# Ordering the uses of PSUM bank 6 in the second attention's pipeline, with re-based semaphore counts in the FFN phases

A Trainium2 kernel in raw Bass, reviewed for correctness before it was run.

## The reference

~~~python
import numpy as np
import jax
import jax.numpy as jnp
def _softmax(x, axis=-1):
    return jax.nn.softmax(x, axis=axis)
def _gelu(x):
    return jax.nn.gelu(x, approximate=True)
def _silu(x):
    return jax.nn.silu(x)
def _sigmoid(x):
    return jax.nn.sigmoid(x)
def _layernorm(x, axis=-1, eps=1e-05):
    m = jnp.mean(x, axis=axis, keepdims=True)
    v = jnp.var(x, axis=axis, keepdims=True)
    return (x - m) / jnp.sqrt(v + eps)
def _scatter_add(tgt, idx, src, axis=0):
    return tgt.at[idx].add(src)
def _segment_sum(src, seg, n):
    return jax.ops.segment_sum(src, seg, n)
kernel_name = 'mk_hybrid_d1_jaxref_r8_b95f43'
def setup_inputs(seed: int=0):
    np.random.seed(seed)
    _w = jnp.asarray
    def _L0_attn_a_setup():
        import jax, jax.numpy as jnp
        import numpy as np
        H = 128
        NH = 32
        D = H // NH
        M = 2
        BMIN, BMAX = (0.85, 0.9995)
        EPS = 1e-06
        ROPE_BASE = 10000.0
        LN_EPS = 1e-05
        def _rope(u, cos, sin):
            half = D // 2
            u1, u2 = (u[..., :half], u[..., half:])
            return jnp.concatenate([u1 * cos - u2 * sin, u1 * sin + u2 * cos], axis=-1)
        def _forward(x, Wq, Wk, Wv, Wbeta, bbeta, Wmix, bmix, Wout, bout, ln_g, ln_b):
            b, t, _ = x.shape
            q = (x @ Wq.T).reshape(b, t, NH, D)
            k = (x @ Wk.T).reshape(b, t, NH, D)
            v = (x @ Wv.T).reshape(b, t, NH, D)
            half = D // 2
            inv_freq = 1.0 / ROPE_BASE ** (jnp.arange(half, dtype=jnp.float32) / half)
            freqs = jnp.arange(t, dtype=jnp.float32)[:, None] * inv_freq
            cos = jnp.cos(freqs)[None, :, None, :]
            sin = jnp.sin(freqs)[None, :, None, :]
            q = _rope(q, cos, sin)
            k = _rope(k, cos, sin)
            phi_q = jax.nn.elu(q) + 1.0
            phi_k = jax.nn.elu(k) + 1.0
            beta = jnp.clip(jax.nn.sigmoid((x @ Wbeta.T + bbeta).reshape(b, t, NH, M)), BMIN, BMAX)
            mix = jax.nn.softmax((x @ Wmix.T + bmix).reshape(b, t, NH, M), axis=-1)
            def step(carry, xs):
                S, K = carry
                pq, pk, vt, bt, mt = xs
                K = K * bt[..., None] + pk[:, :, None, :]
                S = S * bt[..., None, None] + pk[:, :, None, :, None] * vt[:, :, None, None, :]
                num = jnp.einsum('bhd,bhmdc->bhmc', pq, S)
                den = jnp.einsum('bhd,bhmd->bhm', pq, K) + EPS
                y = jnp.sum(num / den[..., None] * mt[..., None], axis=2)
                return ((S, K), y)
            S0 = jnp.zeros((b, NH, M, D, D), x.dtype)
            K0 = jnp.zeros((b, NH, M, D), x.dtype)
            tf = lambda a: jnp.moveaxis(a, 1, 0)
            _, ys = jax.lax.scan(step, (S0, K0), (tf(phi_q), tf(phi_k), tf(v), tf(beta), tf(mix)))
            y = jnp.moveaxis(ys, 0, 1).reshape(b, t, H) @ Wout.T + bout
            z = x + y
            mu = z.mean(-1, keepdims=True)
            var = ((z - mu) ** 2).mean(-1, keepdims=True)
            return (z - mu) / jnp.sqrt(var + LN_EPS) * ln_g + ln_b
        key = jax.random.key(seed)
        ks = jax.random.split(key, 8)
        b, t = (4, 128)
        x = jax.random.normal(ks[0], (b, t, H), jnp.float32)
        sc = (6.0 / (H + H)) ** 0.5
        Wq = jax.random.uniform(ks[1], (H, H), jnp.float32, -sc, sc)
        Wk = jax.random.uniform(ks[2], (H, H), jnp.float32, -sc, sc)
        Wv = jax.random.uniform(ks[3], (H, H), jnp.float32, -sc, sc)
        Wout = jax.random.uniform(ks[4], (H, H), jnp.float32, -sc, sc)
        bout = jnp.zeros((H,), jnp.float32)
        scb = (6.0 / (H + NH * M)) ** 0.5
        Wbeta = jax.random.uniform(ks[5], (NH * M, H), jnp.float32, -scb, scb)
        targets = jnp.linspace(BMIN, BMAX, M)
        bbeta = jnp.tile(jnp.log(targets / (1.0 - targets)), NH)
        Wmix = jnp.zeros((NH * M, H), jnp.float32)
        bmix = jnp.zeros((NH * M,), jnp.float32)
        ln_g = jnp.ones((H,), jnp.float32)
        ln_b = jnp.zeros((H,), jnp.float32)
        return dict(x=x, Wq=Wq, Wk=Wk, Wv=Wv, Wbeta=Wbeta, bbeta=bbeta, Wmix=Wmix, bmix=bmix, Wout=Wout, bout=bout, ln_g=ln_g, ln_b=ln_b)
    _L0_attn_a_in = _L0_attn_a_setup()
    def _L0_attn_b_setup():
        import math
        import jax, jax.numpy as jnp
        import numpy as np
        B, T, C = (2, 256, 128)
        HEADS = 16
        HD = C // HEADS
        def _rope_tables(seq_len, dim):
            pos = jnp.arange(seq_len, dtype=jnp.float32)
            freqs = 1.0 / 10000.0 ** (jnp.arange(0, dim, 2, dtype=jnp.float32) / dim)
            ang = pos[:, None] * freqs[None, :]
            return (jnp.sin(ang)[None, :, None, :], jnp.cos(ang)[None, :, None, :])
        def _apply_rope(t, sin, cos, dim):
            t1, t2 = (t[..., :dim // 2], t[..., dim // 2:])
            return jnp.concatenate([t1 * cos + t2 * sin, t1 * sin - t2 * cos], axis=-1)
        key = jax.random.key(seed)
        ks = jax.random.split(key, 5)
        s = 0.02
        return {'x': jax.random.normal(ks[0], (B, T, C), jnp.float32), 'Wq': jax.random.normal(ks[1], (C, C), jnp.float32) * s, 'bq': jnp.zeros((C,), jnp.float32), 'Wk': jax.random.normal(ks[2], (C, HD), jnp.float32) * s, 'bk': jnp.zeros((HD,), jnp.float32), 'Wv': jax.random.normal(ks[3], (C, HD), jnp.float32) * s, 'bv': jnp.zeros((HD,), jnp.float32), 'Wo': jax.random.normal(ks[4], (C, C), jnp.float32) * s, 'bo': jnp.zeros((C,), jnp.float32)}
    _L0_attn_b_in = _L0_attn_b_setup()
    def _L0_ffn_setup():
        import jax, jax.numpy as jnp
        import numpy as np
        NUM_EXPERTS = 8
        HIDDEN = 128
        FFN = 512
        BATCH = 2
        SEQ = 256
        key = jax.random.key(seed)
        k_x, k_g, k_u, k_d = jax.random.split(key, 4)
        scale_in = 1.0 / np.sqrt(HIDDEN)
        scale_mid = 1.0 / np.sqrt(FFN)
        return {'hidden_states': jax.random.normal(k_x, (BATCH, SEQ, HIDDEN), dtype=jnp.float32), 'Wg': jax.random.normal(k_g, (NUM_EXPERTS, HIDDEN, FFN), dtype=jnp.float32) * scale_in, 'Wu': jax.random.normal(k_u, (NUM_EXPERTS, HIDDEN, FFN), dtype=jnp.float32) * scale_in, 'Wd': jax.random.normal(k_d, (NUM_EXPERTS, FFN, HIDDEN), dtype=jnp.float32) * scale_mid}
    _L0_ffn_in = _L0_ffn_setup()
    _d = {'L0_attn_a_x': _L0_attn_a_in['x'], 'L0_attn_a_Wq': _L0_attn_a_in['Wq'], 'L0_attn_a_Wk': _L0_attn_a_in['Wk'], 'L0_attn_a_Wv': _L0_attn_a_in['Wv'], 'L0_attn_a_Wbeta': _L0_attn_a_in['Wbeta'], 'L0_attn_a_bbeta': _L0_attn_a_in['bbeta'], 'L0_attn_a_Wmix': _L0_attn_a_in['Wmix'], 'L0_attn_a_bmix': _L0_attn_a_in['bmix'], 'L0_attn_a_Wout': _L0_attn_a_in['Wout'], 'L0_attn_a_bout': _L0_attn_a_in['bout'], 'L0_attn_a_ln_g': _L0_attn_a_in['ln_g'], 'L0_attn_a_ln_b': _L0_attn_a_in['ln_b'], 'L0_attn_b_Wq': _L0_attn_b_in['Wq'], 'L0_attn_b_bq': _L0_attn_b_in['bq'], 'L0_attn_b_Wk': _L0_attn_b_in['Wk'], 'L0_attn_b_bk': _L0_attn_b_in['bk'], 'L0_attn_b_Wv': _L0_attn_b_in['Wv'], 'L0_attn_b_bv': _L0_attn_b_in['bv'], 'L0_attn_b_Wo': _L0_attn_b_in['Wo'], 'L0_attn_b_bo': _L0_attn_b_in['bo'], 'L0_ffn_Wg': _L0_ffn_in['Wg'], 'L0_ffn_Wu': _L0_ffn_in['Wu'], 'L0_ffn_Wd': _L0_ffn_in['Wd']}
    _x0 = _d['L0_attn_a_x']
    _d['L0_attn_a_x'] = jax.random.normal(jax.random.fold_in(jax.random.key(seed), 1), (16, 256, 128), dtype=_x0.dtype)
    del _x0
    return _d
def reference(L0_attn_a_x, L0_attn_a_Wq, L0_attn_a_Wk, L0_attn_a_Wv, L0_attn_a_Wbeta, L0_attn_a_bbeta, L0_attn_a_Wmix, L0_attn_a_bmix, L0_attn_a_Wout, L0_attn_a_bout, L0_attn_a_ln_g, L0_attn_a_ln_b, L0_attn_b_Wq, L0_attn_b_bq, L0_attn_b_Wk, L0_attn_b_bk, L0_attn_b_Wv, L0_attn_b_bv, L0_attn_b_Wo, L0_attn_b_bo, L0_ffn_Wg, L0_ffn_Wu, L0_ffn_Wd):
    def _L0_attn_a_ref(x, Wq, Wk, Wv, Wbeta, bbeta, Wmix, bmix, Wout, bout, ln_g, ln_b):
        import jax, jax.numpy as jnp
        import numpy as np
        H = 128
        NH = 32
        D = H // NH
        M = 2
        BMIN, BMAX = (0.85, 0.9995)
        EPS = 1e-06
        ROPE_BASE = 10000.0
        LN_EPS = 1e-05
        def _rope(u, cos, sin):
            half = D // 2
            u1, u2 = (u[..., :half], u[..., half:])
            return jnp.concatenate([u1 * cos - u2 * sin, u1 * sin + u2 * cos], axis=-1)
        def _forward(x, Wq, Wk, Wv, Wbeta, bbeta, Wmix, bmix, Wout, bout, ln_g, ln_b):
            b, t, _ = x.shape
            q = (x @ Wq.T).reshape(b, t, NH, D)
            k = (x @ Wk.T).reshape(b, t, NH, D)
            v = (x @ Wv.T).reshape(b, t, NH, D)
            half = D // 2
            inv_freq = 1.0 / ROPE_BASE ** (jnp.arange(half, dtype=jnp.float32) / half)
            freqs = jnp.arange(t, dtype=jnp.float32)[:, None] * inv_freq
            cos = jnp.cos(freqs)[None, :, None, :]
            sin = jnp.sin(freqs)[None, :, None, :]
            q = _rope(q, cos, sin)
            k = _rope(k, cos, sin)
            phi_q = jax.nn.elu(q) + 1.0
            phi_k = jax.nn.elu(k) + 1.0
            beta = jnp.clip(jax.nn.sigmoid((x @ Wbeta.T + bbeta).reshape(b, t, NH, M)), BMIN, BMAX)
            mix = jax.nn.softmax((x @ Wmix.T + bmix).reshape(b, t, NH, M), axis=-1)
            def step(carry, xs):
                S, K = carry
                pq, pk, vt, bt, mt = xs
                K = K * bt[..., None] + pk[:, :, None, :]
                S = S * bt[..., None, None] + pk[:, :, None, :, None] * vt[:, :, None, None, :]
                num = jnp.einsum('bhd,bhmdc->bhmc', pq, S)
                den = jnp.einsum('bhd,bhmd->bhm', pq, K) + EPS
                y = jnp.sum(num / den[..., None] * mt[..., None], axis=2)
                return ((S, K), y)
            S0 = jnp.zeros((b, NH, M, D, D), x.dtype)
            K0 = jnp.zeros((b, NH, M, D), x.dtype)
            tf = lambda a: jnp.moveaxis(a, 1, 0)
            _, ys = jax.lax.scan(step, (S0, K0), (tf(phi_q), tf(phi_k), tf(v), tf(beta), tf(mix)))
            y = jnp.moveaxis(ys, 0, 1).reshape(b, t, H) @ Wout.T + bout
            z = x + y
            mu = z.mean(-1, keepdims=True)
            var = ((z - mu) ** 2).mean(-1, keepdims=True)
            return (z - mu) / jnp.sqrt(var + LN_EPS) * ln_g + ln_b
        return _forward(x, Wq, Wk, Wv, Wbeta, bbeta, Wmix, bmix, Wout, bout, ln_g, ln_b)
    def _L0_attn_b_ref(x, Wq, bq, Wk, bk, Wv, bv, Wo, bo):
        import math
        import jax, jax.numpy as jnp
        import numpy as np
        B, T, C = (2, 256, 128)
        HEADS = 16
        HD = C // HEADS
        def _rope_tables(seq_len, dim):
            pos = jnp.arange(seq_len, dtype=jnp.float32)
            freqs = 1.0 / 10000.0 ** (jnp.arange(0, dim, 2, dtype=jnp.float32) / dim)
            ang = pos[:, None] * freqs[None, :]
            return (jnp.sin(ang)[None, :, None, :], jnp.cos(ang)[None, :, None, :])
        def _apply_rope(t, sin, cos, dim):
            t1, t2 = (t[..., :dim // 2], t[..., dim // 2:])
            return jnp.concatenate([t1 * cos + t2 * sin, t1 * sin - t2 * cos], axis=-1)
        Bx, Tx, Cx = x.shape
        q = (x @ Wq + bq).reshape(Bx, Tx, HEADS, HD)
        k = (x @ Wk + bk)[:, :, None, :]
        v = (x @ Wv + bv)[:, :, None, :]
        sin, cos = _rope_tables(Tx, HD)
        q = _apply_rope(q, sin, cos, HD)
        k = _apply_rope(k, sin, cos, HD)
        att = jnp.einsum('bthd,bThd->bhtT', q, k) / math.sqrt(HD)
        causal = jnp.triu(jnp.ones((Tx, Tx), bool), 1)
        att = jnp.where(causal, -jnp.inf, att)
        att = jax.nn.softmax(att, axis=-1)
        out = jnp.einsum('bhtT,bThd->bthd', att, v).reshape(Bx, Tx, Cx)
        return out @ Wo + bo
    def _L0_ffn_ref(hidden_states, Wg, Wu, Wd):
        import jax, jax.numpy as jnp
        import numpy as np
        NUM_EXPERTS = 8
        HIDDEN = 128
        FFN = 512
        BATCH = 2
        SEQ = 256
        B, S, H = hidden_states.shape
        x = hidden_states.reshape(-1, H)
        def expert_step(acc, w):
            wg, wu, wd = w
            h = jax.nn.silu(x @ wg) * (x @ wu)
            return (acc + h @ wd, None)
        acc, _ = jax.lax.scan(expert_step, jnp.zeros_like(x), (Wg, Wu, Wd))
        return acc.reshape(B, S, H)
    x = L0_attn_a_x
    x = x + _L0_attn_a_ref(_layernorm(x, axis=-1), L0_attn_a_Wq, L0_attn_a_Wk, L0_attn_a_Wv, L0_attn_a_Wbeta, L0_attn_a_bbeta, L0_attn_a_Wmix, L0_attn_a_bmix, L0_attn_a_Wout, L0_attn_a_bout, L0_attn_a_ln_g, L0_attn_a_ln_b)
    x = x + _L0_ffn_ref(_layernorm(x, axis=-1), L0_ffn_Wg, L0_ffn_Wu, L0_ffn_Wd)
    x = x + _L0_attn_b_ref(_layernorm(x, axis=-1), L0_attn_b_Wq, L0_attn_b_bq, L0_attn_b_Wk, L0_attn_b_bk, L0_attn_b_Wv, L0_attn_b_bv, L0_attn_b_Wo, L0_attn_b_bo)
    x = x + _L0_ffn_ref(_layernorm(x, axis=-1), L0_ffn_Wg, L0_ffn_Wu, L0_ffn_Wd)
    return x
_drawn_inputs = setup_inputs
def setup_inputs(seed=0):
    import zlib
    import numpy as np
    out = dict(_drawn_inputs(seed))
    spreads = {'L0_attn_a_Wmix': (0.0, 0.374),
     'L0_attn_a_bmix': (0.0, 2.0),
     'L0_attn_a_bout': (0.0, 0.1),
     'L0_attn_a_ln_g': (1.0, 0.2),
     'L0_attn_a_ln_b': (0.0, 0.1),
     'L0_attn_b_bq': (0.0, 0.8),
     'L0_attn_b_bk': (0.0, 0.8),
     'L0_attn_b_bv': (0.0, 0.8),
     'L0_attn_b_bo': (0.0, 0.1)}
    factors = {'L0_attn_a_Wbeta': 6.6,
     'L0_attn_b_Wq': 8.0,
     'L0_attn_b_Wk': 8.0,
     'L0_attn_b_Wv': 8.0,
     'L0_attn_b_Wo': 5.39}
    for name, (base, spread) in spreads.items():
        noise = np.random.default_rng([zlib.crc32(name.encode()), seed]).standard_normal(out[name].shape)
        drawn = base * np.exp(spread * noise) if base else spread * noise
        out[name] = jnp.asarray(drawn.astype(out[name].dtype))
    for name, factor in factors.items():
        out[name] = (out[name] * factor).astype(out[name].dtype)
    return out
~~~

## The kernel before

This version failed with a data race:

~~~text
PsumBankConflict: PSUM bank conflict (core 0): PE WRITE(bank6) and the earlier Activation READ(bank6) both use PSUM bank 2, partitions 0-31, and nothing orders them: the earlier instruction is Activation instruction #624 and engine PE is only synchronized with Activation instructions through #623. Two engines may not access one 2048-byte PSUM bank within the same 32-partition quadrant at the same time, reads included and whether or not their bytes overlap (here partitions 0-127 on Activation and 0-127 on PE): the bank is one single-ported RAM per partition and the hardware does not arbitrate. On trn2 the NEFF runs to completion and NRT reports TRAINIUM_NC_ERROR_TYPE_PSUM_COLLISION (NRT_EXEC_COMPLETED_WITH_ERR, code 1004), a colliding read can return corrupted data and a colliding Activation or DVE write is mostly dropped; measured for every pairing of a PE write, an Activation read or write and a DVE read or write in one block, clean across quadrants and across banks. Order the two with a semaphore wait, or put them on different banks. (neuron-cc's scheduler fences such pairs, in a pass concourse does not run; Tile serializes the accesses to each PSUM bank.)
Prior Instruction I-1378 : ACT Activation wait:S[norm_tp]>=18 out=[dt.float32r@ARENA_R_set+512:[[18432, 128], [1, 512]]] in=[dt.float32@bank6_set:[[512, 128], [1, 512]], 0, 1, 0] func=ActivationFunctionType.Copy  update:S[norm_hi]++1
[cut]
~~~

Parts that the change does not touch are left out, as marked.

~~~python
from contextlib import ExitStack
from types import SimpleNamespace
import numpy as np
import concourse.bass as bass
from concourse import mybir
F32 = mybir.dt.float32
F32R = mybir.dt.float32r
BF16 = mybir.dt.bfloat16
ALU = mybir.AluOpType
ACT = mybir.ActivationFunctionType
AX = mybir.AxisListType
P = 128
NSEQ, SEQ, C = 16, 256, 128
TOK = 512
SUB = TOK // P
NT = NSEQ * SEQ // TOK
SPT = TOK // SEQ
HA, DA, MA = 32, 4, 2
HB, DB = 16, 8
NE, FFN = 8, 512
FC = FFN // P
LN_EPS = 1e-5
DEN_EPS = 1e-6
BMIN, BMAX = 0.85, 0.9995
NG, NJ = 4, 4
RG = 32
MASKED = -1e30
def constants():
# ... lines 29 to 49 left out
    for j in range(NJ):
        hi = np.zeros((P, P), np.float32)
        lo = np.zeros((P, P), np.float32)
        for g in range(NG):
            for x in range(DB):
                src = (NJ * g + j) * DB + x
                hi[src, RG * g + x] = hi[src, RG * g + DB + x] = lo[src, RG * g + 2 * DB + x] = 1
        c[f"qhi_{j}"], c[f"qlo_{j}"] = hi, lo
    hi = np.zeros((P, P), np.float32)
    lo = np.zeros((P, P), np.float32)
    for g in range(NG):
        for x in range(DB):
            hi[x, RG * g + x] = hi[x, RG * g + 2 * DB + x] = lo[x, RG * g + DB + x] = 1
    c["khi"], c["klo"] = hi, lo
    ones = np.zeros((P, P), np.float32)
    for g in range(NG):
# ... lines 66 to 72 left out
_C = constants()
# ... lines 74 to 77 left out
CWIDTH = _at
# ... lines 79 to 85 left out
def after(eng, sem, n):
    if not (isinstance(n, int) and n <= 0):
        eng.wait_ge(sem, n)
def run_steps(eng, step):
# ... lines 90 to 96 left out
def program(nc, a_x, a_Wq, a_Wk, a_Wv, a_Wbeta, a_bbeta, a_Wmix, a_bmix, a_Wout, a_bout, a_ln_g, a_ln_b,
            b_Wq, b_bq, b_Wk, b_bk, b_Wv, b_bv, b_Wo, b_bo, f_Wg, f_Wu, f_Wd, consts, out):
    ctx = ExitStack()
    with ctx:
        def sb(name, shape, dt=F32):
            return ctx.enter_context(nc.sbuf_tensor(name, shape, dt))
        def sem(name):
            return ctx.enter_context(nc.semaphore(name))
# ... lines 105 to 112 left out
        single = {i: ctx.enter_context(nc.psum_tensor(f"bank{i}", [P, 512], F32)) for i in (0, 1, 6, 7)}
        pair = [ctx.enter_context(nc.psum_tensor(f"pair{i}", [P, 2, 512], F32)) for i in range(2)]
        bank = [single[i][:, :] if i in single else pair[i // 2 - 1][:, i % 2, :] for i in range(8)]
        X = sb("X", [P, NT, SUB, C])
        CST = sb("CST", [P, CWIDTH])
# ... lines 118 to 121 left out
        SELR = sb("SELR", [P, 2 * NJ + 4, P], F32R)
        MASKB = sb("MASKB", [P, 3, P], BF16)
        ONES = sb("ONES", [P, P])
        ONESR = sb("ONESR", [1, TOK], F32R)
        HALF = sb("HALF", [P, SUB])
        WOUT = sb("WOUT", [P, C])
        WBH = sb("WBH", [P, 4, P], F32R)
        WBL = sb("WBL", [P, 4, P], F32R)
        WVH = sb("WVH", [P, DB], F32R)
        WVL = sb("WVL", [P, DB], F32R)
        WOB = sb("WOB", [P, C])
        BROW = sb("BROW", [1, 2 * C + DB])
        GB = sb("GB", [P, 2, C])
        BQK = sb("BQK", [P, 4])
        BBETA = sb("BBETA", [P, MA])
        BMIX = sb("BMIX", [P, MA])
        BMIXD = sb("BMIXD", [P, 2])
        XN = sb("XN", [P, 2, SUB, C])
        ST = sb("ST", [P, 2, SUB, 6])
        MV = sb("MV", [P, 2, SUB, 2])
        VE = sb("VE", [P, 2, SUB])
        RSTD = sb("RSTD", [P, 2, SUB])
# ... lines 144 to 147 left out
        ARENA = sb("ARENA", [P, 20224])
        ARENA_R = sb("ARENA_R", [P, 18432], F32R)
# ... lines 150 to 159 left out
        WRAW = take(6, P)
        WT = take(6, P)
        LA = take(12, P)
        WB = take(4, P)
        WQB, WKB, WVB = take(C), take(DB), take(DB)
        rewind()
        S = take(MA, 5, TOK)
        KV = take(5, TOK)
        R1 = take(2, TOK)
        R2 = take(2, TOK)
        U = take(2, TOK)
        EX = take(2, TOK)
        PQ = take(2, TOK)
        TB = take(MA, TOK)
        BETA = take(MA, TOK)
        MIX = take(2, SEQ)
        DP, RC, WGT = take(SEQ), take(SEQ), take(SEQ)
        RS = take(MA, TOK)
        AY = take(MA, TOK)
        Y = take(2, TOK)
        Z = take(SUB, C)
        ZN = take(SUB, C)
        XH = take(2, TOK, dt=F32R)
        XL = take(2, TOK, dt=F32R)
        LAH = take(12, P, dt=F32R)
        LAL = take(12, P, dt=F32R)
# ... lines 186 to 188 left out
        QK = take(2, TOK)
        PT = take(2, HB * SEQ + HB * P)
        OB = take(2, 2, C)
        OT = take(2, 2 * C)
        VA = take(2, SUB, DB + 1)
        NM = take(2, 2, HB)
        RO = take(2, HB)
        take(2, TOK, dt=F32R), take(2, TOK, dt=F32R)
        QKH = take(2, TOK, dt=F32R)
        QKL = take(2, TOK, dt=F32R)
        QST = take(2, NJ, TOK, dt=F32R)
        KST = take(2, TOK, dt=F32R)
        NMP = take(2, 2, NJ, P, dt=F32R)
        Q2 = take(2, NJ, SEQ, dt=F32R)
        rewind()
        YACC = take(NT, TOK)
        WS = take(2, 3, FFN)
        SG = take(2, TOK)
        HF = take(FC, TOK)
        YS = take(2, TOK)
        XTH = take(NT, TOK, dt=F32R)
        XTL = take(NT, TOK, dt=F32R)
        WH = take(2, 3, FFN, dt=F32R)
        WL = take(2, 3, FFN, dt=F32R)
        HH = take(FC, TOK, dt=F32R)
        HL = take(FC, TOK, dt=F32R)
        ld = sems("ld", "x0 x1 x consts wa wb bias")
        pr = sems("prep", "wt wtc la lah lal ones selr wb wbh wbl wout bmix nmp vone")
        PROJ = ["k", "ks", "q", "qs", "b0", "b1", "mx", "v0", "v1", "v2", "v3"]
        PBANK = {n: 1 + i % 3 for i, n in enumerate(PROJ)}
        a_ready = {n: sem(f"a_{n}_ready") for n in PROJ}
        a_used = {n: sem(f"a_{n}_used") for n in PROJ}
        A = sems("a", "u_k u_q ex_k ex_q re_k re_q phi_k phi_q clip scaled beta scan prod0 prod1 num den dp rc wgt rep "
                      "rs ay y z zsum st2 mv2 ve2 rstd2 zn zg zb done")
        NORM = "st mv ve rstd xn tp hi lo"
        norm_sems = sems("norm", NORM)
        def norm_of(phase, **more):
            return SimpleNamespace(**vars(norm_sems), base=phase * NT, **more)
        n_a, n_b = norm_of(0), norm_of(2)
        BPROJ = ["q", "qs", "k", "ks"]
        b_ready = {n: sem(f"b_{n}_ready") for n in BPROJ}
        b_used = {n: sem(f"b_{n}_used") for n in BPROJ}
        B = sems("b", "u_q u_k hi lo v_ready v_used st_ready st_used kst_ready kst_used row_ready row_used nmh nml "
                      "q2_ready q2_used t_ready t_used pv ro o ot otc out done")
        f = [norm_of(2 * i + 1, **vars(sems(f"f{i}", "wload0 wload1 wh wl gate up sil mul hh hl d acc ys back done zero")))
             for i in range(2)]
        stored = sem("stored")
        carried = sem("carried")
        def carry(eng):
            eng.sem_inc(carried, 1)
        x_tok = a_x.rearrange("b t c -> (b t) c").rearrange("(n s p) c -> p n s c", n=NT, p=P)
        o_tok = out.rearrange("b t c -> (b t) c").rearrange("(n s p) c -> p n s c", n=NT, p=P)
# ... lines 241 to 255 left out
        def norm_stats(v, s, t):
            n = s.base + t.n
            after(v, s.mv, SUB * (n - 1))
            for i in range(SUB):
# ... lines 260 to 266 left out
        def norm_rstd(g, s, t):
            n = s.base + t.n
            after(g, s.mv, SUB * (n + 1))
            after(g, s.rstd, n - 1)
# ... lines 271 to 275 left out
        def norm_apply(v, s, t):
            n = s.base + t.n
            after(v, s.rstd, n + 1)
            after(v, s.tp, n - 1)
# ... lines 280 to 282 left out
        def norm_turn(pe, s, t, dst):
            n = s.base + t.n
            after(pe, s.xn, SUB * (n + 1))
            for i in range(SUB):
                m = pe.transpose(dst[:, i * P:(i + 1) * P], XN[:, t.p, i, :], ident)
            m.then_inc(s.tp, 1)
        def norm_hi(act, s, t, src, hi):
            after(act, s.tp, s.base + t.n + 1)
            act.activation(hi, src, ACT.Copy).then_inc(s.hi, 1)
        def norm_lo(v, s, t, src, hi, lo):
            after(v, s.hi, s.base + t.n + 1)
            v.tensor_tensor(lo, src, hi.bitcast(F32), ALU.subtract).then_inc(s.lo, 1)
        BIAS_LOADS = 2 * DA + 5 + 1 + 3 * 2 * HB
        ffn_starts = ((A.done, NT), (B.done, NSEQ))
        @block.sync
        def _(sp):
# ... lines 299 to 321 left out
            for h in range(HB):
                for lo in (0, half):
                    dst = slice(h * DB + lo, h * DB + lo + half)
                    src = slice(h * DB + half - lo, h * DB + 2 * half - lo)
                    sp.dma_start(BQK[dst, 1:2], col(b_bq)[src]).then_inc(ld.bias, 16)
                    sp.dma_start(BQK[dst, 2:3], col(b_bk)[lo:lo + half]).then_inc(ld.bias, 16)
                    sp.dma_start(BQK[dst, 3:4], col(b_bk)[half - lo:2 * half - lo]).then_inc(ld.bias, 16)
            for i in range(2):
                s = f[i]
                wload = (s.wload0, s.wload1)
                sp.wait_ge(*ffn_starts[i])
                def load(x, u):
# ... lines 334 to 336 left out
                    sp.dma_start(WS[:, u, 1, :], f_Wu[x]).then_inc(wload[u], 16)
                    sp.dma_start(WS[:, u, 2, :].rearrange("p (k c) -> p k c", k=FC),
                                 f_Wd[x].rearrange("(k p) c -> p k c", p=P)).then_inc(wload[u], 16)
                load(0, 0)
                load(1, 1)
                with sp.Fori(1, NE // 2) as h:
                    load(2 * h, 0)
                    load(2 * h + 1, 1)
# ... lines 345 to 348 left out
        def ffn_pool(g, i):
# ... lines 350 to 353 left out
            def split(h, u):
                x = 2 * h + u
                g.wait_ge((s.wload0, s.wload1)[u], 48 * (h + 1))
                if not isinstance(x, int):
                    g.wait_ge(s.d, FC + FC * NT * (x - 1))
                carry(g)
                g.tensor_copy(WH[:, u, :, :], WS[:, u, :, :]).then_inc(s.wh, 1)
# ... lines 361 to 364 left out
            split(0, 1)
            with g.Fori(1, NE // 2) as h:
                split(h, 0)
                split(h, 1)
        @block.gpsimd
        def _(g):
# ... lines 371 to 461 left out
                    g.tensor_tensor(RSTD2[:, :], VE2[:, :], HALF[:, :], ALU.pow).then_inc(A.rstd2, 1)
                    after(g, A.zn, SUB * (old.n + 1))
                    g.tensor_tensor(ZN[:, :, :], ZN[:, :, :], spread(GB[:, 0, :], SUB), ALU.mult).then_inc(A.zg, 1)
                    after(g, A.zg, old.n + 1)
                    g.tensor_tensor(ZN[:, :, :], ZN[:, :, :], spread(GB[:, 1, :], SUB), ALU.add).then_inc(A.zb, 1)
                    after(g, A.zb, old.n + 1)
                    g.tensor_tensor(X[:, old.n, :, :], X[:, old.n, :, :], ZN[:, :, :], ALU.add).then_inc(A.done, 1)
                if t.real():
                    after(g, A.scan, 2 * 5 * (t.n + 1))
                    after(g, A.phi_q, t.n + 1)
                    g.tensor_tensor(S[:, 1, :, :], S[:, 1, :, :], spread(PQ[:, t.p, :], 5),
                                    ALU.mult).then_inc(A.prod1, 1)
            g.wait_ge(ld.bias, 16 * BIAS_LOADS)
            run_steps(g, step)
            ffn_pool(g, 0)
            g.wait_ge(f[0].done, NT)
            g.memset(VA[:, :, :, DB], 1.0).then_inc(pr.vone, 1)
            for k in range(2):
                g.tensor_scalar(NMP[:, k, :, :, :].rearrange("p a j r -> p (a j r)"), CST[:, 0:2 * NJ * P], 0.0, None,
                                ALU.mult).then_inc(pr.nmp, 1)
            def step_b(t):
                nxt = t + 1
                if nxt.real():
                    norm_rstd(g, n_b, nxt)
                    for k, name in enumerate("qk"):
                        after(g, b_used[name], nxt.n + 1)
                        after(g, b_used[name + "s"], nxt.n + 1)
                        after(g, B.hi, 2 * nxt.n)
                        after(g, B.lo, 2 * nxt.n)
                        g.tensor_tensor(QK[:, k, :], B1[:, k, :], B2[:, k, :],
                                        ALU.add).then_inc(B.u_q if k == 0 else B.u_k, 1)
            run_steps(g, step_b)
            ffn_pool(g, 1)
        def ffn_act(act, i):
            s = f[i]
            act.wait_ge(*ffn_starts[i])
            def norm(t):
                norm_hi(act, s, t, bank[6 + t.p], XTH[:, t.n, :])
            pairs(act, norm)
            act.sem_inc(s.sil, 1)
            def hi(m, k):
                act.wait_ge(s.mul, m * FC + k + 2)
                act.activation(HH[:, k, :], HF[:, k, :], ACT.Copy).then_inc(s.hh, 1)
            def tile(m):
                for k in range(FC):
                    act.wait_ge(s.gate, m * FC + k + 1)
                    act.wait_ge(s.mul, m * FC + k)
                    act.activation(SG[:, k % 2, :], bank[k % 2], ACT.Silu).then_inc(s.sil, 1)
                    if k >= 1:
                        hi(m, k - 1)
                hi(m, FC - 1)
            with act.Fori(0, NE * NT // 2) as h:
                tile(2 * h)
                tile(2 * h + 1)
            def stage(t):
                after(act, s.acc, 1 + NT * NE)
                after(act, s.back, t.n - 1)
                act.activation(YS[:, t.p, :], YACC[:, t.n, :], ACT.Copy).then_inc(s.ys, 1)
            pairs(act, stage)
        @block.scalar
        def _(act):
            for k in range(6):
                w = P if k in (0, 1, 2, 5) else HA * MA
                act.wait_ge(pr.wt, k + 1)
                act.activation(WT[:, k, 0:w], bank[k][:, 0:w], ACT.Copy).then_inc(pr.wtc, 1)
            act.wait_ge(ld.bias, 16 * BIAS_LOADS)
            act.wait_ge(ld.consts, 16)
            act.activation(BBETA[:, :], BBETA[:, :], ACT.Copy, scale=0.5).then_inc(pr.bmix, 1)
            def step(t):
                nxt, old = t + 1, t + -1
                if t.real():
                    for k, name in enumerate("kq"):
                        u, ex, re, phi = ((A.u_k, A.ex_k, A.re_k, A.phi_k), (A.u_q, A.ex_q, A.re_q, A.phi_q))[k]
                        act.wait_ge(u, t.n + 1)
                        after(act, phi, t.n)
                        act.activation(EX[:, k, :], U[:, k, :], ACT.Exp).then_inc(ex, 1)
                        act.wait_ge(ex, t.n + 1)
                        act.activation(U[:, k, :], U[:, k, :], ACT.Relu).then_inc(re, 1)
                    for m in range(MA):
                        act.wait_ge(a_ready[f"b{m}"], t.n + 1)
                        after(act, A.scaled, t.n)
                        act.activation(TB[:, m, :], bank[PBANK[f"b{m}"]], ACT.Tanh, bias=BBETA[:, m:m + 1],
                                       scale=0.5).then_inc(a_used[f"b{m}"], 1)
                    act.wait_ge(a_ready["mx"], t.n + 1)
                    after(act, A.wgt, t.n - 1)
                    act.activation(MIX[:, t.p, :], bank[PBANK["mx"]][:, 0:SEQ], ACT.Tanh, bias=BMIXD[:, 1:2],
                                   scale=0.5).then_inc(a_used["mx"], 1)
                if old.real():
                    for m in range(MA):
                        act.wait_ge(A.rep, 2 * old.n + m + 1)
                        after(act, A.ay, 2 * old.n)
                        act.activation(RS[:, m, :], bank[7], ACT.Copy).then_inc(A.rs, 1)
                if nxt.real():
                    after(act, a_ready["v3"], nxt.n - 1)
                    norm_hi(act, n_a, nxt, bank[0], XH[:, nxt.p, :])
# ... lines 557 to 576 left out
                    after(act, B.pv, o - 1)
                    for k in range(6):
                        act.wait_ge(B.t_ready, 6 * o + k + 1)
                        act.activation(PT[:, ob, k * 2 * TOK:(k + 1) * 2 * TOK].rearrange("p (a b) -> p a b", a=2),
                                       pair[k % 2][:, :, :], ACT.Exp, scale=DB ** -0.5).then_inc(B.t_used, 1)
            def step_b(t):
                nxt = t + 1
                for b in range(SPT):
                    n = t.n * SPT + b if isinstance(t.n, int) else None
                    slot(t, b, n is None or 0 <= n - 1 < NSEQ, n is None or 0 <= n - 2 < NSEQ)
                    if b == 0 and nxt.real():
                        after(act, B.v_ready, nxt.n - 1)
                        norm_hi(act, n_b, nxt, bank[6], XH[:, nxt.p, :])
                    if b == 1 and nxt.real():
                        for k in range(2):
                            act.wait_ge((B.u_q, B.u_k)[k], nxt.n + 1)
                            after(act, B.kst_ready, nxt.n)
                            act.activation(QKH[:, k, :], QK[:, k, :], ACT.Copy).then_inc(B.hi, 1)
                        for j in range(NJ):
                            act.wait_ge(B.st_ready, NJ * nxt.n + j + 1)
                            after(act, B.q2_ready, 4 * (nxt.n - 1))
                            after(act, B.row_ready, 24 * (nxt.n - 1))
                            act.activation(QST[:, nxt.p, j, :], bank[6], ACT.Copy).then_inc(B.st_used, 1)
                        act.wait_ge(B.kst_ready, nxt.n + 1)
                        after(act, B.t_ready, 12 * (nxt.n - 1))
                        act.activation(KST[:, nxt.p, :], bank[6], ACT.Copy).then_inc(B.kst_used, 1)
            act.wait_ge(f[0].done, NT)
            run_steps(act, step_b)
            ffn_act(act, 1)
        def ffn_pe(pe, i):
            s = f[i]
            pe.wait_ge(*ffn_starts[i])
            def norm(t):
                after(pe, s.lo, s.base + t.n - 1)
                norm_turn(pe, s, t, bank[6 + t.p])
            pairs(pe, norm)
            pe.sem_inc(s.d, FC)
            def gate_up(m, t, u, k):
                cols = slice(k * P, (k + 1) * P)
                pe.wait_ge(s.sil, m * FC + k)
                split_product(pe, bank[k % 2], WH[:, u, 0, cols], WL[:, u, 0, cols],
                              XTH[:, t, :], XTL[:, t, :]).then_inc(s.gate, 1)
                pe.wait_ge(s.mul, m * FC + k)
                split_product(pe, bank[2 + k % 2], WH[:, u, 1, cols], WL[:, u, 1, cols],
                              XTH[:, t, :], XTL[:, t, :]).then_inc(s.up, 1)
            def down(m, u, p, k):
                cols = slice(k * P, (k + 1) * P)
                if k == 0:
                    pe.wait_ge(s.acc, m)
                pe.wait_ge(s.hl, m * FC + k + 1)
                split_product(pe, bank[4 + p], WH[:, u, 2, cols], WL[:, u, 2, cols], HH[:, k, :], HL[:, k, :],
                              start=(k == 0), stop=(k == FC - 1)).then_inc(s.d, 1)
            def tile(m, t, u, p, before):
                gate_up(m, t, u, 0)
                if before is not None:
                    down(m - 1, before, 1 - p, 2)
                gate_up(m, t, u, 1)
                if before is not None:
                    down(m - 1, before, 1 - p, 3)
                gate_up(m, t, u, 2)
                down(m, u, p, 0)
                gate_up(m, t, u, 3)
                down(m, u, p, 1)
            pe.wait_ge(s.lo, s.base + NT)
            with pe.Fori(0, NE // 2) as e:
                for u in range(2):
                    first = (2 * e + u) * NT
                    pe.wait_ge(s.wl, 2 * e + u + 1)
                    tile(first, 0, u, 0, None if u == 0 else 0)
                    tile(first + 1, 1, u, 1, u)
                    with pe.Fori(1, NT // 2) as h:
                        tile(first + 2 * h, 2 * h, u, 0, u)
                        tile(first + 2 * h + 1, 2 * h + 1, u, 1, u)
                last = (2 * e + 2) * NT - 1
                down(last, 1, 1, 2)
                down(last, 1, 1, 3)
            def back(t):
                after(pe, s.ys, t.n + 1)
                after(pe, s.done, t.n - 1)
                for k in range(SUB):
                    m = pe.transpose(bank[6 + t.p][:, k * P:(k + 1) * P], YS[:, t.p, k * P:(k + 1) * P], ident)
                m.then_inc(s.back, 1)
            pairs(pe, back)
        @block.tensor
        def _(pe):
            pe.wait_ge(ld.consts, 16)
            pe.wait_ge(ld.wa, 96)
            for k in range(6):
# ... lines 665 to 687 left out
            def step(t):
                nxt, old = t + 1, t + -1
                if t.real():
                    pe.wait_ge(n_a.lo, t.n + 1)
                    project(t, PROJ[:7], last_use)
                if old.real():
# ... lines 694 to 724 left out
                if nxt.real():
                    after(pe, n_a.lo, nxt.n)
                    norm_turn(pe, n_a, nxt, bank[0])
            pe.wait_ge(pr.lal, 1)
# ... lines 729 to 733 left out
            SQ, SL, SK, SKL, SKONE, SID = 0, NJ, 2 * NJ, 2 * NJ + 1, 2 * NJ + 2, 2 * NJ + 3
# ... lines 735 to 772 left out
                    else:
                        m = pe.matmul(r3(bk, NJ), MASKB[:, 2, :], spread(MASKB[:, 1, :], NJ), start=False, stop=True,
                                      skip_group_check=True)
                m.then_inc(B.t_ready, 1)
            def turn_out(n, b):
                pe.wait_ge(B.o, n + 1)
                for a in range(2):
                    m = pe.transpose(bank[7][:, a * P:(a + 1) * P], OB[:, b, a, :], ident)
                m.then_inc(B.ot, 1)
            def project_out(n, b):
                pe.wait_ge(B.otc, n + 1)
                for a in range(2):
                    dst = bank[7][:, a * P:(a + 1) * P]
                    pe.matmul(dst, OT[:, b, a * P:(a + 1) * P], WOB[:, :], start=True, stop=False)
                    m = pe.matmul(dst, ONES[0:1, :], BROW[:, C:2 * C], start=False, stop=True)
                m.then_inc(B.out, 1)
            def stack2(o, p, ob):
                pe.wait_ge(B.nml, 2 * (o + 1))
                for h in range(2):
                    pe.wait_ge(B.q2_used, 2 * o + h) if not (isinstance(o, int) and 2 * o + h <= 0) else None
                    seq = slice(ob * SEQ, (ob + 1) * SEQ)
                    for x in range(2):
                        j = 2 * h + x
                        dst = bank[6][:, x * SEQ:(x + 1) * SEQ]
                        pe.matmul(dst, SELR[:, SID, :], QST[:, p, j, seq], start=True, stop=False)
                        for a in range(2):
                            m = pe.matmul(dst[:, a * P:(a + 1) * P], NMP[:, ob, a, j, :], SELR[:, SID, :],
                                          start=False, stop=(a == 1))
                    m.then_inc(B.q2_ready, 1)
            def step_b(t):
                nxt = t + 1
                fixed = isinstance(t.n, int)
                for b in range(SPT):
                    n = t.n * SPT + b
                    here = t.real()
                    has1 = not fixed or 0 <= n - 1 < NSEQ
                    has2 = not fixed or 0 <= n - 2 < NSEQ
                    ob, op = 1 - b, (t.p if b == 1 else 1 - t.p)
                    if has1:
                        stack2(n - 1, op, ob)
                    if has2:
                        turn_out(n - 2, b)
                    for k in range(12):
                        if here:
                            if k == 0 and b == 0:
                                pe.wait_ge(B.st_used, NJ * (t.n + 1))
                                pe.wait_ge(B.kst_used, t.n + 1)
                            rows(t, b, k)
                        if has1 and k % 2 == 1:
                            if k == 1:
                                pe.wait_ge(B.q2_used, 2 * n)
                            cols(n - 1, op, ob, k // 2)
                        if k == 5 and has2:
                            project_out(n - 2, b)
                    if b == 0 and nxt.real():
                        norm_turn(pe, n_b, nxt, bank[6])
                    if b == 1 and nxt.real():
                        pe.wait_ge(n_b.lo, n_b.base + nxt.n + 1)
                        for k, name in enumerate(BPROJ):
                            if k:
                                pe.wait_ge(b_used[BPROJ[k - 1]], nxt.n + 1)
                            split_product(pe, bank[6], WBH[:, k, :], WBL[:, k, :], XH[:, nxt.p, :],
                                          XL[:, nxt.p, :]).then_inc(b_ready[name], 1)
                        pe.wait_ge(b_used[BPROJ[-1]], nxt.n + 1)
                        for k in range(SUB):
                            dst = bank[6][:, k * DB:(k + 1) * DB]
                            c = slice(k * P, (k + 1) * P)
                            pe.matmul(dst, XH[:, nxt.p, c], WVH[:, :], start=True, stop=False)
                            pe.matmul(dst, XL[:, nxt.p, c], WVH[:, :], start=False, stop=False)
                            pe.matmul(dst, XH[:, nxt.p, c], WVL[:, :], start=False, stop=False)
                            m = pe.matmul(dst, ONES[0:1, :], BROW[:, 2 * C:], start=False, stop=True)
                        m.then_inc(B.v_ready, 1)
                        pe.wait_ge(B.v_used, nxt.n + 1)
                        for j in range(NJ):
                            if j == 0:
                                pe.wait_ge(B.hi, 2 * (nxt.n + 1))
                                pe.wait_ge(B.lo, 2 * (nxt.n + 1))
                            else:
                                pe.wait_ge(B.st_used, NJ * nxt.n + j)
                            pe.matmul(bank[6], SELR[:, SQ + j, :], QKH[:, 0, :], start=True, stop=False)
                            pe.matmul(bank[6], SELR[:, SL + j, :], QKL[:, 0, :], start=False,
                                      stop=True).then_inc(B.st_ready, 1)
                        pe.wait_ge(B.st_used, NJ * (nxt.n + 1))
                        pe.matmul(bank[6], SELR[:, SK, :], QKH[:, 1, :], start=True, stop=False)
                        pe.matmul(bank[6], SELR[:, SKL, :], QKL[:, 1, :], start=False, stop=False)
                        pe.matmul(bank[6], SELR[0:1, SKONE, :], ONESR[:, :], start=False,
                                  stop=True).then_inc(B.kst_ready, 1)
                    if has1:
                        pe.wait_ge(B.t_used, 6 * n)
                        values_wait = t.n + 1 if b == 1 else t.n
                        after(pe, B.v_used, values_wait)
                        do_values(n - 1, op, ob)
            def do_values(o, p, ob):
                after(pe, B.done, o)
                acc = bank[7][:, 0:2 * HB * (DB + 1)].rearrange("p (a h c) -> p a h c", a=2, h=HB)
                lo = PT[:, ob, 0:HB * SEQ].rearrange("p (y z x j t) -> p y z x j t", y=2, z=2, x=2, j=2)
                hi = PT[:, ob, HB * SEQ:].rearrange("p (h t) -> p h t", h=HB)
                for h in range(HB):
                    g, j = h // NJ, h % NJ
                    at_lo = lo[:, g // 2, j // 2, g % 2, j % 2, :]
                    pe.matmul(acc[:, 0, h, :], at_lo[:, 0:P], VA[:, p, 2 * ob, :], start=True, stop=True)
                    pe.matmul(acc[:, 1, h, :], at_lo[:, P:SEQ], VA[:, p, 2 * ob, :], start=True, stop=False)
                    m = pe.matmul(acc[:, 1, h, :], hi[:, h, :], VA[:, p, 2 * ob + 1, :], start=False, stop=True)
                m.then_inc(B.pv, 1)
            pe.wait_ge(f[0].done, NT)
            pe.wait_ge(pr.selr, 2 * NJ + 4 + 3 + SUB)
            pe.wait_ge(pr.wbl, 2)
            pe.wait_ge(pr.nmp, 2)
            pe.wait_ge(pr.vone, 1)
            run_steps(pe, step_b)
            ffn_pe(pe, 1)
        def ffn_dve(v, i):
            s = f[i]
            v.wait_ge(*ffn_starts[i])
            def norm(t):
                norm_stats(v, s, t)
                norm_apply(v, s, t)
                norm_lo(v, s, t, bank[6 + t.p], XTH[:, t.n, :], XTL[:, t.n, :])
            pairs(v, norm)
            v.sem_inc(s.mul, 1)
            v.sem_inc(s.acc, 1)
            v.wait_ge(s.zero, 1)
            def mul(m, k):
                v.wait_ge(s.up, m * FC + k + 1)
                v.wait_ge(s.sil, m * FC + k + 2)
                v.wait_ge(s.d, m * FC + k + 1)
                v.tensor_tensor(HF[:, k, :], SG[:, k % 2, :], bank[2 + k % 2], ALU.mult).then_inc(s.mul, 1)
            def lo(m, k):
                v.wait_ge(s.hh, m * FC + k + 1)
                v.tensor_tensor(HL[:, k, :], HF[:, k, :], HH[:, k, :].bitcast(F32), ALU.subtract).then_inc(s.hl, 1)
            def add(m, t, p):
                v.wait_ge(s.d, (m + 2) * FC)
                v.tensor_tensor(YACC[:, t, :], YACC[:, t, :], bank[4 + p], ALU.add).then_inc(s.acc, 1)
            def tile(m, p, before):
                mul(m, 0)
                mul(m, 1)
                lo(m, 0)
                if before is not None:
                    add(m - 1, before, 1 - p)
                mul(m, 2)
                lo(m, 1)
                mul(m, 3)
                lo(m, 2)
                lo(m, 3)
            with v.Fori(0, NE // 2) as e:
                for u in range(2):
                    first = (2 * e + u) * NT
                    tile(first, 0, None if u == 0 else NT - 1)
                    tile(first + 1, 1, 0)
                    with v.Fori(1, NT // 2) as h:
                        tile(first + 2 * h, 0, 2 * h - 1)
                        tile(first + 2 * h + 1, 1, 2 * h)
                add((2 * e + 2) * NT - 1, NT - 1, 1)
            def residual(t):
                after(v, s.back, t.n + 1)
                v.tensor_tensor(X[:, t.n, :, :], X[:, t.n, :, :], by_sub(bank[6 + t.p]), ALU.add).then_inc(s.done, 1)
            pairs(v, residual)
        @block.vector
        def _(v):
            v.wait_ge(ld.bias, 16 * BIAS_LOADS)
            v.wait_ge(ld.consts, 16)
            v.tensor_tensor(BMIXD[:, 0:1], BMIX[:, 0:1], BMIX[:, 1:2], ALU.subtract).then_inc(pr.bmix, 1)
            v.wait_ge(pr.bmix, 2)
            v.tensor_scalar(BMIXD[:, 1:2], BMIXD[:, 0:1], cst("sign"), 0.5, ALU.mult, ALU.mult).then_inc(pr.bmix, 1)
# ... lines 937 to 950 left out
            def step(t):
                nxt, old = t + 1, t + -1
                if nxt.real():
                    if isinstance(nxt.n, int) and nxt.n < 2:
                        v.wait_ge((ld.x0, ld.x1)[nxt.n], 16)
                    else:
# ... lines 957 to 1047 left out
            def normalise(o, ob):
                v.wait_ge(B.pv, o + 1)
                after(v, B.o, o)
                acc = bank[7][:, 0:2 * HB * (DB + 1)].rearrange("p (a h c) -> p (a h) c", a=2, h=HB)
                ro = RO[:, :, :].rearrange("p a h -> p (a h)")
                v.reciprocal(ro, acc[:, :, DB]).then_inc(B.ro, 1)
                v.wait_ge(B.ro, o + 1)
                after(v, B.ot, o - 1)
                v.tensor_tensor(OB[:, ob, :, :].rearrange("p a (h c) -> p (a h) c", h=HB), acc[:, :, 0:DB],
                                spread_in(ro, DB), ALU.mult).then_inc(B.o, 1)
            def residual_b(n, t_n, b):
# ... lines 1059 to 1067 left out
            def step_b(t):
                nxt = t + 1
                fixed = isinstance(t.n, int)
                for b in range(SPT):
                    n = t.n * SPT + b
                    has1 = not fixed or 0 <= n - 1 < NSEQ
                    has2 = not fixed or 0 <= n - 2 < NSEQ
                    if b == 0 and nxt.real():
                        norm_stats(v, n_b, nxt)
                        norm_apply(v, n_b, nxt)
                    if t.real():
                        maxima(t, b)
                    if has2:
                        residual_b(n - 2, t.n - 1, b)
                    if b == 0 and nxt.real():
                        after(v, B.v_ready, nxt.n - 1)
                        norm_lo(v, n_b, nxt, bank[6], XH[:, nxt.p, :], XL[:, nxt.p, :])
                    if b == 1 and nxt.real():
                        rope_b(nxt, 0, "q", "cos_b", B1[:, 0, :], BQK[:, 0:1])
                        rope_b(nxt, 0, "qs", "sin_b", B2[:, 0, :], BQK[:, 1:2])
# ... lines 1088 to 1093 left out
                        for k in range(2):
                            v.wait_ge(B.hi, 2 * nxt.n + k + 1)
                            after(v, B.kst_ready, nxt.n)
                            v.tensor_tensor(QKL[:, k, :], QK[:, k, :], QKH[:, k, :].bitcast(F32),
                                            ALU.subtract).then_inc(B.lo, 1)
                    if has1:
                        normalise(n - 1, 1 - b)
# ... lines 1101 to 1105 left out
_INS = ["L0_attn_a_" + n for n in "x Wq Wk Wv Wbeta bbeta Wmix bmix Wout bout ln_g ln_b".split()] + \
       ["L0_attn_b_" + n for n in "Wq bq Wk bk Wv bv Wo bo".split()] + ["L0_ffn_" + n for n in "Wg Wu Wd".split()]
def kernel(**inputs):
# ... lines 1109 to 1114 left out
    for name in _INS:
        a = _np.ascontiguousarray(inputs[name])
        arrays[f"in_{name}_dram"] = a
        args.append(nc.dram_tensor(f"in_{name}_dram", a.shape, _mybir.dt.from_np(a.dtype), kind="ExternalInput").ap())
    tables = _np.concatenate(list(_C.values()), axis=1)
    arrays["in_tables_dram"] = tables
    args.append(nc.dram_tensor("in_tables_dram", tables.shape, _mybir.dt.float32, kind="ExternalInput").ap())
    shape = inputs["L0_attn_a_x"].shape
    args.append(nc.dram_tensor("out_0_dram", shape, _mybir.dt.float32, kind="ExternalOutput").ap())
# ... lines 1124 to 1127 left out
~~~

## The change

The second attention phase sends the normalised-input transposes, the projections, the stacked queries and keys, and the max-corrected queries through PSUM bank 6. The change makes the Tensor engine wait until the previous contents of that bank have been read before `stack2` writes it, once for each half of a step. In the two FFN phases the starting credits of `sil`, `mul` and `acc` rise from 1 to 2 and every wait on them rises by one. The first trip then waits for a real increment, and the steady-state distances stay as they were.

~~~diff
--- before.py
+++ after.py
@@ -497,25 +497,25 @@
             act.wait_ge(*ffn_starts[i])
             def norm(t):
                 norm_hi(act, s, t, bank[6 + t.p], XTH[:, t.n, :])
             pairs(act, norm)
-            act.sem_inc(s.sil, 1)
+            act.sem_inc(s.sil, 2)
             def hi(m, k):
-                act.wait_ge(s.mul, m * FC + k + 2)
+                act.wait_ge(s.mul, m * FC + k + 3)
                 act.activation(HH[:, k, :], HF[:, k, :], ACT.Copy).then_inc(s.hh, 1)
             def tile(m):
                 for k in range(FC):
                     act.wait_ge(s.gate, m * FC + k + 1)
-                    act.wait_ge(s.mul, m * FC + k)
+                    act.wait_ge(s.mul, m * FC + k + 1)
                     act.activation(SG[:, k % 2, :], bank[k % 2], ACT.Silu).then_inc(s.sil, 1)
                     if k >= 1:
                         hi(m, k - 1)
                 hi(m, FC - 1)
             with act.Fori(0, NE * NT // 2) as h:
                 tile(2 * h)
                 tile(2 * h + 1)
             def stage(t):
-                after(act, s.acc, 1 + NT * NE)
+                after(act, s.acc, 2 + NT * NE)
                 after(act, s.back, t.n - 1)
                 act.activation(YS[:, t.p, :], YACC[:, t.n, :], ACT.Copy).then_inc(s.ys, 1)
             pairs(act, stage)
         @block.scalar
@@ -612,18 +612,18 @@
             pairs(pe, norm)
             pe.sem_inc(s.d, FC)
             def gate_up(m, t, u, k):
                 cols = slice(k * P, (k + 1) * P)
-                pe.wait_ge(s.sil, m * FC + k)
+                pe.wait_ge(s.sil, m * FC + k + 1)
                 split_product(pe, bank[k % 2], WH[:, u, 0, cols], WL[:, u, 0, cols],
                               XTH[:, t, :], XTL[:, t, :]).then_inc(s.gate, 1)
-                pe.wait_ge(s.mul, m * FC + k)
+                pe.wait_ge(s.mul, m * FC + k + 1)
                 split_product(pe, bank[2 + k % 2], WH[:, u, 1, cols], WL[:, u, 1, cols],
                               XTH[:, t, :], XTL[:, t, :]).then_inc(s.up, 1)
             def down(m, u, p, k):
                 cols = slice(k * P, (k + 1) * P)
                 if k == 0:
-                    pe.wait_ge(s.acc, m)
+                    pe.wait_ge(s.acc, m + 1)
                 pe.wait_ge(s.hl, m * FC + k + 1)
                 split_product(pe, bank[4 + p], WH[:, u, 2, cols], WL[:, u, 2, cols], HH[:, k, :], HL[:, k, :],
                               start=(k == 0), stop=(k == FC - 1)).then_inc(s.d, 1)
             def tile(m, t, u, p, before):
@@ -808,8 +808,12 @@
                     has1 = not fixed or 0 <= n - 1 < NSEQ
                     has2 = not fixed or 0 <= n - 2 < NSEQ
                     ob, op = 1 - b, (t.p if b == 1 else 1 - t.p)
                     if has1:
+                        if b == 1 and nxt.real():
+                            pe.wait_ge(n_b.lo, n_b.base + nxt.n + 1)
+                        if b == 0 and here:
+                            pe.wait_ge(B.kst_used, t.n + 1)
                         stack2(n - 1, op, ob)
                     if has2:
                         turn_out(n - 2, b)
                     for k in range(12):
@@ -888,14 +892,14 @@
                 norm_stats(v, s, t)
                 norm_apply(v, s, t)
                 norm_lo(v, s, t, bank[6 + t.p], XTH[:, t.n, :], XTL[:, t.n, :])
             pairs(v, norm)
-            v.sem_inc(s.mul, 1)
-            v.sem_inc(s.acc, 1)
+            v.sem_inc(s.mul, 2)
+            v.sem_inc(s.acc, 2)
             v.wait_ge(s.zero, 1)
             def mul(m, k):
                 v.wait_ge(s.up, m * FC + k + 1)
-                v.wait_ge(s.sil, m * FC + k + 2)
+                v.wait_ge(s.sil, m * FC + k + 3)
                 v.wait_ge(s.d, m * FC + k + 1)
                 v.tensor_tensor(HF[:, k, :], SG[:, k % 2, :], bank[2 + k % 2], ALU.mult).then_inc(s.mul, 1)
             def lo(m, k):
                 v.wait_ge(s.hh, m * FC + k + 1)
~~~

## The check

The check is the build for the chip, then a run in the instruction-level simulator with its race detector on. The run must end, and the outputs must be finite and agree with the reference within bounds. The ways it can end:

A. it passes
B. a data race: two accesses to the same memory (SBUF, PSUM or DRAM) that nothing orders, a PSUM bank conflict among them
C. a semaphore race: a wait that different increments can meet, or an increment or clear that is not ordered with a wait and can change what the wait sees
D. deadlock or hang: instructions wait on each other for ever, whether the build finds the cycle, the simulator stops, or the run times out
E. NaN or inf turns up in an output or on the way
F. wrong values: finite, but they differ from the reference by more than the check allows
G. a read of memory that was never written or still holds another tile's data, or an access out of bounds
H. the build refuses the kernel: no space, an operand or instruction that the hardware rules do not allow, or a check of the builder such as low-precision accumulation
I. the chip stops the program with an error

## The review, before the run

**Bank 6, second half of a step (b == 1).** The reported conflict is `norm_hi` of tile 1 (`norm_tp>=18` = 16 + 1 + 1) against the first write of `stack2(0)`. PE now waits `n_b.lo >= n_b.base + nxt.n + 1`. That increment comes from the DVE subtract, which reads bank 6 itself after `after(v, s.hi, s.base + t.n + 1)`. The wait therefore covers both readers. At t = 7 `nxt` is not real, but no `norm_turn` ran either, so the bank's last reader is the Q2 copy, covered by `q2_used`.

**Bank 6, first half (b == 0).** The last write of the previous step is the KST stack, which Activation reads. The new `pe.wait_ge(B.kst_used, t.n + 1)` precedes `stack2`. At t = 0 `has1` is false, and the old wait at `k == 0` serves `norm_turn`. At t = 8 `here` is false, and the last bank 6 use was `stack2(14)`, covered by `q2_used >= 2 * o`.

**The other bank 6 writers.**
- `norm_turn` follows `pe.wait_ge(B.q2_used, 2 * n)` at k = 1.
- The first projection follows the `n_b.lo` wait and, where `stack2` ran, the `q2_used` wait at k = 1; each later projection waits for the previous `b_used`, and the value projection waits for the last `b_used`.
- The query stack waits for `v_used`, then `st_used`.
- The key stack waits for the full `st_used`.

**Deadlock from the earlier `lo` wait.** Before `norm_lo(nxt)`, DVE needs `maxima(t,0)` and `residual_b(n-2)`. Activation needs its b = 0 slot and the transpose. PE issues their inputs of this step in its b = 0 half: `stack2`, `turn_out`, rows, cols and `project_out` at k = 5, then `norm_turn`. `do_values(n-1)` also precedes the new wait. Nothing needed comes from PE's b = 1 half of this step, so no cycle appears. The `kst_used` wait depends only on the previous step.

**FFN counts.** With credit 2:
- `gate_up` waits `sil >= 4m+k+1`, so 4m+k-1 silus are done. Silu k-2 has released the bank, as before.
- Silu waits `mul >= 4m+k+1`, so multiply k-2 has released `SG`.
- `hi` waits k+3, so multiply k is done.
- DVE `mul` waits `sil` k+3, so silu k is done.
- `down` waits `acc >= m+1`, so m-1 adds are done and bank 4+p is free.
- `stage` waits 2 + 64, the exact total.

Every visible use moved. At trip 0 the waits for 1 and 2 are met by the credits, issued after the norm loops. Those loops already had to finish before PE passed `s.lo`. `s.d` keeps its credit of 4 and its old waits. Jumping past a waited value is not new: `s.d` already did that.

**Bank 7.** `do_values`, `normalise` (`B.o`), `turn_out`, the OT copy (`otc`), `project_out`, `residual_b` and `B.done` form a closed chain. `do_values(n-1)` waits `done >= n-1`.

**Buffers.**
- XH is reused after `v_ready >= nxt.n-1`.
- QST is reused after `q2_ready >= 4(nxt-1)` and `row_ready >= 24(nxt-1)`.
- KST is reused after `t_ready >= 12(nxt-1)`. All three counts match a two-deep buffer.
- PT waits `pv >= o-1`, and OB waits `ot >= o-1`.
- FFN buffers overlaying attention buffers start after `B.done >= 16`, which is downstream of the last PE reads.

**PSUM accumulation.** The PSUM page of the Trainium skill says a starting matmul clears the bank's written bits but keeps its data. In `stack2` the x = 0 group is complete before x = 1 starts, so its values survive. Its two 128-column additions land inside the 256 columns just written.

**Numerics.** The change touches no arithmetic. The PT index layout agrees with the `lo` and `hi` views in `do_values`. The a = 0 queries use only the first key block, as causality requires.

**Least trusted place.** The earlier run stopped at the first `stack2` write. Everything downstream (Q2 copies, `cols`, exponentials, values, output projection) has not been shown to run, and parts of `cols`, `maxima` and the Activation slot are not visible. A second unordered pair there is the main risk. A wrong value is the next.

A 0.64, B 0.14, C 0.03, D 0.05, E 0.02, F 0.07, G 0.02, H 0.02, I 0.01

Forecast: A.

## The result

The version passed the check.

## Why

The earlier run fixes the first place. The Activation read that conflicted waits `S[norm_tp]>=18`. NT is 8, so `n_b` has base 16, and `s.base + t.n + 1` = 18 gives tile 1. That is the `norm_hi` of step t = 0, b = 0. The details of the PE write are cut. In PE's code, the next bank 6 write after `norm_turn` of tile 1 is `stack2(0)`, in the b = 1 half.

**`stack2` with b == 1.** The old `pe.wait_ge(n_b.lo, n_b.base + nxt.n + 1)` stood only before the projections, after `stack2`. The new copy stands before `stack2`. At t = 0 it asks for 18. That increment comes from the DVE subtract in `norm_lo`, which reads bank 6 and itself waits on `s.hi`. One wait thus covers the Activation read and the DVE read. Going by the printed waits, waiting on `hi` alone would have left the DVE read unordered.

**`stack2` with b == 0.** The last bank 6 write of the step before is the key stack, read by `act.activation(KST[:, nxt.p, :], bank[6], ACT.Copy)`. At t = 1 the new `pe.wait_ge(B.kst_used, t.n + 1)` asks for 2, and the copies for tiles 0 and 1 give exactly 2. The old wait at `k == 0` came after `stack2`. At t = 8 `here` is false. `stack2(15)` then waits `q2_used` >= 30, the two copies for each of the stacks 0 to 14.

**No cycle from the earlier waits.** The DVE `norm_lo` and the Activation `norm_hi` stand in their b = 0 halves. The visible PE inputs to them, `norm_turn` among them, are issued in PE's b = 0 half or, like `v_ready`, in an earlier step, ahead of the new wait. `maxima` is left out. The run ended, so no cycle is hidden there.

**FFN counts.** Credits and waits move together:
- Before, `sil` had credit 1 and `gate_up` waited 4m+k. Now the credit is 2 and the wait is 4m+k+1. Both need 4m+k-1 silus.
- `hi` waits `mul` at k + 3 with credit 2, so multiply k is done. Left at k + 2, Activation could read `HF[:, k, :]` with nothing ordering it after multiply k.
- `stage` waits 2 + 64, the credit plus every add.

Raising the waits but not the credits would have hung the first trip. In Activation's code silu 1 follows silu 0, and it would wait for `mul` 2 with the count at 1. DVE would stand at its first multiply, waiting for `sil` 3 with the count at 2. Each would wait for the other. Not run.

The sum inside `stack2` is unchanged. Each 256-column group ends before the next `start=True`, so clearing the written bits of the bank does not cut off an open sum.

**What the evidence does not settle.** PE passes `pe.wait_ge(f[0].done, NT)` before the second attention, so the first FFN phase finished under the old counts before the conflict was reported. The old count distances equal the new ones. Nothing shows that the re-basing was needed. A version with only the b == 1 wait was not run either, so no run shows whether the b == 0 wait was needed as well.

## On a chip

No run on a chip is shown. The kernel's Exp, Tanh and Silu come from piecewise-cubic tables there, with errors of up to 165 ULP measured for exp over [1,2) on the ScalarE page of the Trainium skill. Whether the chip's output stays within the check's bounds is open; the tool message adds that a PSUM collision there returns code 1004, possibly with corrupted data.

## The review in hindsight

The review was right. Two steps decided it. It identified the conflicting read by arithmetic (`norm_tp>=18` = 16 + 1 + 1), and it saw that the `lo` increment "comes from the DVE subtract, which reads bank 6 itself", so that one wait covers both readers. It then went on past the reported spot to every other writer of bank 6 in the second attention, including the t = 7 and t = 8 ends where `nxt` or `here` is false.

Its deadlock trace put PE's inputs of the step in the b = 0 half, ahead of the new wait. That is the right test for a wait that has been moved earlier. The FFN list worked through the visible uses of the three re-based counters except the wait on `mul` in `gate_up`, which it covered only by noting that every visible use moved; that wait needs 4m+k-1 multiplies before and after.

It did not remark that the first FFN phase must have completed in the earlier run, since PE waits `f[0].done` before the second attention. That would have shown the old count distances already working once, and the new ones equal them. The doubt about hidden lines downstream was fair, and the passing run closed it.

## What to carry to other kernels

When a bank conflict is reported on a PSUM bank that several stages share, list all writers of that bank in the writing engine's order, and check that a wait on the last reader stands before each, not only before the pair named in the message. Before relying on a wait on the last of several readers on different engines, check that this reader itself waits for the others to finish. When a wait moves earlier, check that none of what it waits for depends on work the same engine issues later. When a starting credit changes, recount every wait on that semaphore, including the wait for the final total.
